# Vector-engine attention loop: on-chip column fetch interleaved with the segment scans, with keys and one-hots prepared one block ahead

A Trainium2 kernel in raw Bass, reviewed for correctness before it was run.

## The reference

~~~python
import numpy as np
import jax
import jax.numpy as jnp
def _softmax(x, axis=-1):
    return jax.nn.softmax(x, axis=axis)
def _gelu(x):
    return jax.nn.gelu(x, approximate=True)
def _silu(x):
    return jax.nn.silu(x)
def _sigmoid(x):
    return jax.nn.sigmoid(x)
def _layernorm(x, axis=-1, eps=1e-05):
    m = jnp.mean(x, axis=axis, keepdims=True)
    v = jnp.var(x, axis=axis, keepdims=True)
    return (x - m) / jnp.sqrt(v + eps)
def _scatter_add(tgt, idx, src, axis=0):
    return tgt.at[idx].add(src)
def _segment_sum(src, seg, n):
    return jax.ops.segment_sum(src, seg, n)
kernel_name = 'mk_gnn_resnorm_d2_gnn_r8_d99752'
def setup_inputs(seed: int=0):
    np.random.seed(seed)
    _w = jnp.asarray
    def _rec_inputs():
        import jax
        import jax.numpy as jnp
        _gk = jax.random.key(seed)
        x = -0.0009044 + 1 * jax.random.normal(jax.random.fold_in(_gk, 1), (12500, 32), jnp.float32)
        _s = jax.random.randint(jax.random.fold_in(_gk, 2), (200000,), 0, 12500, jnp.int32)
        _d = jax.random.randint(jax.random.fold_in(_gk, 3), (200000,), 0, 12500, jnp.int32)
        _loop = jnp.arange(12500, dtype=jnp.int32)
        src = jnp.concatenate([_s, _d, _loop])
        dst = jnp.concatenate([_d, _s, _loop])
        _o = jnp.argsort(dst, stable=True)
        src = src[_o]
        dst = dst[_o]
        edge_attr_32 = 0.000196303 + 1.00016 * jax.random.normal(jax.random.fold_in(_gk, 11), (412500, 32), jnp.float32)
        return (x, src, dst, edge_attr_32)
    x, src, dst, edge_attr_32 = _rec_inputs()
    def _L0_gnn_setup():
        import jax, jax.numpy as jnp
        import numpy as np
        N_NODES = 6250
        N_EDGES = 100000
        X_DIM = 32
        E_DIM = 32
        HID = 64
        OUT = 32
        key = jax.random.key(seed)
        ks = jax.random.split(key, 6)
        x = jax.random.normal(ks[0], (N_NODES, X_DIM), dtype=jnp.float32)
        edge_index = jax.random.randint(ks[1], (2, N_EDGES), 0, N_NODES, dtype=jnp.int64)
        edge_attr = jax.random.normal(ks[2], (N_EDGES, E_DIM), dtype=jnp.float32)
        in_dim = 2 * X_DIM + E_DIM
        W1 = jax.random.normal(ks[3], (in_dim, HID), dtype=jnp.float32) * (1.0 / np.sqrt(in_dim))
        b1 = jnp.zeros((HID,), dtype=jnp.float32)
        W2 = jax.random.normal(ks[4], (HID, OUT), dtype=jnp.float32) * (1.0 / np.sqrt(HID))
        b2 = jnp.zeros((OUT,), dtype=jnp.float32)
        return {'x': x, 'edge_index': edge_index, 'edge_attr': edge_attr, 'W1': W1, 'b1': b1, 'W2': W2, 'b2': b2}
    _L0_gnn_all = _L0_gnn_setup()
    _L0_gnn_in = {k: v for k, v in _L0_gnn_all.items() if k in ('W1', 'b1', 'W2', 'b2')}
    del _L0_gnn_all
    def _L1_gnn_setup():
        import jax, jax.numpy as jnp
        import numpy as np
        N_NODES = 12500
        N_EDGES = 400000
        D = 32
        def _gat(x, edge_index, W, att_s, att_d, bias, heads, ch, neg_slope):
            n = x.shape[0]
            h = (x @ W.T).reshape(n, heads, ch)
            a_s = (h * att_s[None]).sum(-1)
            a_d = (h * att_d[None]).sum(-1)
            src, dst = (edge_index[0], edge_index[1])
            logits = jax.nn.leaky_relu(a_s[src] + a_d[dst], neg_slope)
            m = jax.ops.segment_max(logits, dst, num_segments=n)
            m = jnp.where(jnp.isfinite(m), m, 0.0)
            ex = jnp.exp(logits - m[dst])
            denom = jax.ops.segment_sum(ex, dst, num_segments=n)
            alpha = ex / (denom[dst] + 1e-16)
            out = jax.ops.segment_sum(alpha[:, :, None] * h[src], dst, num_segments=n)
            return out.reshape(n, heads * ch) + bias
        key = jax.random.key(seed)
        ks = jax.random.split(key, 16)
        x = jax.random.normal(ks[0], (N_NODES, D), dtype=jnp.float32)
        edge_index = jax.random.randint(ks[1], (2, N_EDGES), 0, N_NODES, dtype=jnp.int64)
        s = 1.0 / np.sqrt(D)
        return {'x': x, 'edge_index': edge_index, 'W1': jax.random.normal(ks[2], (32, D), dtype=jnp.float32) * s, 'att_s1': jax.random.normal(ks[3], (2, 16), dtype=jnp.float32) * 0.05, 'att_d1': jax.random.normal(ks[4], (2, 16), dtype=jnp.float32) * 0.05, 'b1': jnp.full((32,), 0.1, dtype=jnp.float32), 'ea1': jnp.ones((1,), dtype=jnp.float32), 'W2': jax.random.normal(ks[5], (32, 32), dtype=jnp.float32) * s, 'att_s2': jax.random.normal(ks[6], (2, 16), dtype=jnp.float32) * 0.05, 'att_d2': jax.random.normal(ks[7], (2, 16), dtype=jnp.float32) * 0.05, 'b2': jnp.full((32,), 0.1, dtype=jnp.float32), 'W3': jax.random.normal(ks[8], (32, 32), dtype=jnp.float32) * s, 'att_s3': jax.random.normal(ks[9], (1, 32), dtype=jnp.float32) * 0.05, 'att_d3': jax.random.normal(ks[10], (1, 32), dtype=jnp.float32) * 0.05, 'b3': jnp.full((32,), 0.1, dtype=jnp.float32)}
    _L1_gnn_all = _L1_gnn_setup()
    _L1_gnn_in = {k: v for k, v in _L1_gnn_all.items() if k in ('W1', 'att_s1', 'att_d1', 'b1', 'ea1', 'W2', 'att_s2', 'att_d2', 'b2', 'W3', 'att_s3', 'att_d3', 'b3')}
    del _L1_gnn_all
    return {'x': x, 'src': src, 'dst': dst, 'edge_attr_32': edge_attr_32, 'L0_gnn_W1': _L0_gnn_in['W1'], 'L0_gnn_b1': _L0_gnn_in['b1'], 'L0_gnn_W2': _L0_gnn_in['W2'], 'L0_gnn_b2': _L0_gnn_in['b2'], 'L1_gnn_W1': _L1_gnn_in['W1'], 'L1_gnn_att_s1': _L1_gnn_in['att_s1'], 'L1_gnn_att_d1': _L1_gnn_in['att_d1'], 'L1_gnn_b1': _L1_gnn_in['b1'], 'L1_gnn_ea1': _L1_gnn_in['ea1'], 'L1_gnn_W2': _L1_gnn_in['W2'], 'L1_gnn_att_s2': _L1_gnn_in['att_s2'], 'L1_gnn_att_d2': _L1_gnn_in['att_d2'], 'L1_gnn_b2': _L1_gnn_in['b2'], 'L1_gnn_W3': _L1_gnn_in['W3'], 'L1_gnn_att_s3': _L1_gnn_in['att_s3'], 'L1_gnn_att_d3': _L1_gnn_in['att_d3'], 'L1_gnn_b3': _L1_gnn_in['b3']}
def reference(x, src, dst, edge_attr_32, L0_gnn_W1, L0_gnn_b1, L0_gnn_W2, L0_gnn_b2, L1_gnn_W1, L1_gnn_att_s1, L1_gnn_att_d1, L1_gnn_b1, L1_gnn_ea1, L1_gnn_W2, L1_gnn_att_s2, L1_gnn_att_d2, L1_gnn_b2, L1_gnn_W3, L1_gnn_att_s3, L1_gnn_att_d3, L1_gnn_b3):
    import jax
    import jax.numpy as jnp
    def _L0_gnn_ref(x, edge_index, edge_attr, W1, b1, W2, b2):
        import jax, jax.numpy as jnp
        import numpy as np
        N_NODES = 6250
        N_EDGES = 100000
        X_DIM = 32
        E_DIM = 32
        HID = 64
        OUT = 32
        num_nodes = x.shape[0]
        rol, col = (edge_index[0], edge_index[1])
        e_feat = jnp.concatenate([x[rol], x[col], edge_attr], axis=-1)
        h = jax.nn.relu(e_feat @ W1 + b1)
        v = h @ W2 + b2
        x_cand = jax.ops.segment_max(v, col, num_segments=num_nodes)
        return jnp.maximum(x_cand, x[:, -v.shape[-1]:])
    def _L1_gnn_ref(x, edge_index, W1, att_s1, att_d1, b1, ea1, W2, att_s2, att_d2, b2, W3, att_s3, att_d3, b3):
        import jax, jax.numpy as jnp
        import numpy as np
        N_NODES = 12500
        N_EDGES = 400000
        D = 32
        def _gat(x, edge_index, W, att_s, att_d, bias, heads, ch, neg_slope):
            n = x.shape[0]
            h = (x @ W.T).reshape(n, heads, ch)
            a_s = (h * att_s[None]).sum(-1)
            a_d = (h * att_d[None]).sum(-1)
            src, dst = (edge_index[0], edge_index[1])
            logits = jax.nn.leaky_relu(a_s[src] + a_d[dst], neg_slope)
            m = jax.ops.segment_max(logits, dst, num_segments=n)
            m = jnp.where(jnp.isfinite(m), m, 0.0)
            ex = jnp.exp(logits - m[dst])
            denom = jax.ops.segment_sum(ex, dst, num_segments=n)
            alpha = ex / (denom[dst] + 1e-16)
            out = jax.ops.segment_sum(alpha[:, :, None] * h[src], dst, num_segments=n)
            return out.reshape(n, heads * ch) + bias
        h = _gat(x, edge_index, W1, att_s1, att_d1, b1, heads=2, ch=16, neg_slope=0.01)
        scale = jnp.tanh(ea1)[0]
        scale = jnp.where(scale < 0.1, 1.0, scale)
        h = h * scale
        h = h + 0.05 * jax.lax.stop_gradient(h)
        h = jax.nn.elu(h)
        h = jnp.clip(h, -3.0, 3.0)
        h = _gat(h, edge_index, W2, att_s2, att_d2, b2, heads=2, ch=16, neg_slope=0.2)
        h = jax.nn.elu(h)
        h = jnp.clip(h, -3.0, 3.0)
        out = _gat(h, edge_index, W3, att_s3, att_d3, b3, heads=1, ch=32, neg_slope=0.2)
        return out
    edge_index = jnp.stack([src, dst])
    x = _layernorm(x + _L0_gnn_ref(x, edge_index, edge_attr_32, L0_gnn_W1, L0_gnn_b1, L0_gnn_W2, L0_gnn_b2), axis=-1)
    x = _layernorm(x + _L1_gnn_ref(x, edge_index, L1_gnn_W1, L1_gnn_att_s1, L1_gnn_att_d1, L1_gnn_b1, L1_gnn_ea1, L1_gnn_W2, L1_gnn_att_s2, L1_gnn_att_d2, L1_gnn_b2, L1_gnn_W3, L1_gnn_att_s3, L1_gnn_att_d3, L1_gnn_b3), axis=-1)
    return x
_drawn_inputs = setup_inputs
def setup_inputs(seed=0):
    import zlib
    import numpy as np
    out = dict(_drawn_inputs(seed))
    spreads = {'L0_gnn_b1': (0.0, 0.1),
     'L0_gnn_b2': (0.0, 0.1),
     'L1_gnn_b1': (0.10000000149011612, 0.6),
     'L1_gnn_b2': (0.10000000149011612, 0.6),
     'L1_gnn_b3': (0.10000000149011612, 0.6)}
    factors = {'L1_gnn_att_d1': 200.0,
     'L1_gnn_att_s2': 55.376,
     'L1_gnn_att_d2': 200.0,
     'L1_gnn_att_s3': 200.0,
     'L1_gnn_att_d3': 200.0}
    for name, (base, spread) in spreads.items():
        noise = np.random.default_rng([zlib.crc32(name.encode()), seed]).standard_normal(out[name].shape)
        drawn = base * np.exp(spread * noise) if base else spread * noise
        out[name] = jnp.asarray(drawn.astype(out[name].dtype))
    for name, factor in factors.items():
        out[name] = (out[name] * factor).astype(out[name].dtype)
    return out
~~~

## The kernel before

This version passed the check below.

Parts that the change does not touch are left out, as marked.

~~~python
import concourse.bass as bass
from concourse import mybir
from contextlib import ExitStack
F32 = mybir.dt.float32
BF16 = mybir.dt.bfloat16
F16 = mybir.dt.float16
F32R = mybir.dt.float32r
I32 = mybir.dt.int32
ALU = mybir.AluOpType
ACT = mybir.ActivationFunctionType
X = mybir.AxisListType.X
P = 128
LOW = -3.0e38
ROUND = 12582912.0
def gnn_program(nc, x, src, dst, edge, w1, b1, w2, b2, gat, ea1, out):
    N, D = x.shape
    E = src.shape[0]
    HID = w1.shape[1]
    COLS = -(-E // P)
    EP = P * COLS
    REAL = E - (P - 1) * COLS
    NCOL = -(-N // P)
    NP = P * NCOL
    NREAL = N - (P - 1) * NCOL
    CB = 64
    NB = COLS // CB
    TAIL = COLS - NB * CB
    ROUNDS = NB // 2
    assert NB == 2 * ROUNDS and 0 < TAIL and REAL > (NB - 1) * CB and REAL < NB * CB
    assert 0 < NREAL < NCOL and EP + NP < 1 << 24
    GW = 4
    GB = CB // GW
    GT = -(-TAIL // GW)
    HW = 18
    ROW = 2 * HW
    KD = ROW + 2
    KG = 15
    PG = CB - KG
    C1 = 14
    C2 = NCOL // C1
    FG = 2 * (HW - 1)
    RE, RT, RS = 3, 2, 4
    assert NCOL == C1 * C2 and C1 * FG <= 512 and C2 * P <= 1024 and KG >= RS
    def before_reuse(i, n0, ring):
        if i < ring:
            if isinstance(n0, int) and n0 == 0:
# ... lines 47 to 50 left out
    OH = 16
    OHN = COLS // OH
    OHT = COLS - OHN * OH
    NQ = -(-NCOL // 4)
    QUARTERS = [(0, 28), (28, 56), (56, 84), (84, NCOL)]
    EARLY = 16
    ZW = 586
    assert EARLY % 2 == 0 and all(c0 % 4 == 0 for c0, _ in QUARTERS)
    assert COLS % 11 == 0 and 2 * COLS == 11 * ZW
    LOADS = 7 + 3 * 6
    SLOPES = [0.01, 0.2, 0.2]
    xd_d = nc.dram_tensor("xd_d", (EP + NP, D), F32, kind="Internal").ap()
    xs_d = nc.dram_tensor("xs_d", (EP, D), F32, kind="Internal").ap()
    ad_d = nc.dram_tensor("ad_d", (EP + NP, 2), F32, kind="Internal").ap()
    scan0_d = nc.dram_tensor("scan0_d", (EP, D), F32, kind="Internal").ap()
    scan_d = nc.dram_tensor("scan_d", (EP, ROW), F32, kind="Internal").ap()
    table_d = nc.dram_tensor("table_d", (NP, ROW), F32, kind="Internal").ap()
    adn_d = nc.dram_tensor("adn_d", (NP, 2), F32, kind="Internal").ap()
    xd_v = xd_d[0:EP, :].rearrange("(p j) f -> p j f", p=P)
    ad_v = ad_d[0:EP, :].rearrange("(p j) h -> p j h", p=P)
    recs_d = [nc.dram_tensor(f"recs{i}_d", (EP, 3), F32, kind="Internal").ap() for i in range(3)]
    edge_s = nc.dram_tensor("edge_s", (EP, D), F32, kind="Internal").ap()
    xs_v = xs_d.rearrange("(p j) f -> p j f", p=P)
    scan0_v = scan0_d.rearrange("(p j) f -> p j f", p=P)
    scan_v = scan_d.rearrange("(p j) f -> p j f", p=P)
    ctx = ExitStack()
    with ctx:
        def sb(name, shape, dt=F32):
            return ctx.enter_context(nc.sbuf_tensor(name, shape, dt))
        def sem(name):
            return ctx.enter_context(nc.semaphore(name))
        src_i = sb("src_i", [P, COLS], I32)
        def over(name, tensor_at, shape, dt):
            return nc.alloc_sbuf_tensor_at(name, shape, dt, offset=tensor_at)
        dst_at = -(-nc.sbuf_base // 32) * 32
        dst_f = sb("dst_f", [P, COLS])
        onehot_e = [dst_f[:, i * C2 * P // 2:(i + 1) * C2 * P // 2].bitcast(BF16) for i in range(RE)]
        oht = over("onehot_t", dst_at + RE * C2 * P * 2, [P, RT, C2 * P], F32R)
        onehot_t = [oht[:, i, :] for i in range(RT)]
        assert RE * C2 * P * 2 + RT * C2 * P * 4 <= COLS * 4
        keys = sb("keys", [P, NB, KG])
        c1s = sb("c1s", [P, NB, KG])
        key_b = sb("key_b", [P, KG])
        iota_key = sb("iota_key", [P, C2 * P], F16)
        iota_c1 = sb("iota_c1", [P, C1])
        ident_b = sb("ident_b", [P, P], BF16)
        index = sb("index", [P, 2, CB], I32)
        same = sb("same", [P, COLS])
        reset = sb("reset", [P, COLS])
        adf = sb("adf", [P, COLS, 2])
        hi_f = adf[:, :, :].rearrange("p j h -> p (j h)")[:, 0:COLS]
        lo_f = adf[:, :, :].rearrange("p j h -> p (j h)")[:, COLS:2 * COLS]
        ring0_at = -(-nc.sbuf_base // 32) * 32
        ring0 = sb("ring0", [P, 2 * 3 * CB * D])
        slot0 = [ring0[:, k * 3 * CB * D:(k + 1) * 3 * CB * D].rearrange("p (j f) -> p j f", f=3 * D)
                 for k in range(2)]
        work = ring0[:, 0:4 * NQ * D].rearrange("p (c f) -> p c f", f=D)
        work2 = ring0[:, 4 * NQ * D:8 * NQ * D].rearrange("p (c f) -> p c f", f=D)
        tab = ring0[:, 2 * NCOL * FG:2 * NCOL * FG + 4 * NQ * ROW].rearrange("p (c f) -> p c f", f=ROW)
        assert 8 * NQ * D <= 2 * NCOL * FG and 2 * NCOL * FG + 4 * NQ * ROW <= 6 * CB * D
        parts = over("parts", ring0_at, [P, 2, NCOL * FG], F32R)
# ... lines 112 to 116 left out
        OHB = OH * (P + NCOL)
        onehot = [ringg[:, ZW + k * OHB // 2:ZW + (k + 1) * OHB // 2].bitcast(BF16) for k in range(2)]
        oh_hi = [o[:, 0:OH * P].rearrange("p (j n) -> p j n", n=P) for o in onehot]
        oh_lo = [o[:, OH * P:OHB].rearrange("p (j n) -> p j n", n=NCOL) for o in onehot]
        recs = ring0[:, 0:3 * COLS].rearrange("p (j r) -> p j r", r=3)
        sort_mem = ringg[:, ZW:ZW + 4 * P + 3 * P + D + 8]
        base, cnt = (sort_mem[:, i * 2 * P:(i + 1) * 2 * P].rearrange("p (m d) -> p m d", m=2) for i in range(2))
        oh_s, upper_b, ones_b = (sort_mem[:, (8 + i) * P // 2:(9 + i) * P // 2].bitcast(BF16) for i in range(3))
        places = sort_mem[:, 11 * P // 2:13 * P // 2]
        erow = sort_mem[:, 7 * P:7 * P + D]
        key = sort_mem[:, 7 * P + D:7 * P + D + 8]
        ones_f = sb("ones_f", [P, P])
        rec = sb("rec", [P, 3])
        pos_i = sb("pos_i", [P, 1], I32)
        flag_i = sb("flag_i", [1, 1], I32)
        digits = sb("digits", [P, 2, OH], BF16)
        xt_sb = sb("xt_sb", [P, 2, 512])
        picked = xt_sb[:, :, :].rearrange("p a n -> p (a n)")[:, 0:2 * C1 * FG].rearrange("p (a n) -> p a n", a=2)
        h_sb = sb("h_sb", [2 * HID, 2, 256])
        onehot_c1 = h_sb[:, :, :].rearrange("p a n -> p (a n)")[:, 0:KG * C1].rearrange("p (i c) -> p i c", c=C1)
        iota_ki = xt_sb[:, :, :].rearrange("p a n -> p (a n)").bitcast(I32)[:, 0:C2 * P]
        same_b = sb("same_b", [P, CB])
        reset_b = sb("reset_b", [P, CB])
        fillc = sb("fillc", [P, D])
        maxc = sb("maxc", [P, ROW])
        lg = sb("lg", [P, 2, CB])
        mx = sb("mx", [P, 2, CB + 1])
        ex_in = sb("ex_in", [P, 2, 2, CB])
        ex = sb("ex", [P, 2, 2, CB])
        sumc = sb("sumc", [P, ROW])
        x1 = sb("x1", [P, 4 * NQ, D])
        xn = x1[:, 0:NCOL, :]
        nd_all = sb("nd_all", [P, 2 * CB * D])
        nd = nd_all[:, 0:NCOL * ROW].rearrange("p (c f) -> p c f", f=ROW)
        stage = [nd_all[:, k * CB * D:(k + 1) * CB * D].rearrange("p (j f) -> p j f", f=D) for k in range(2)]
        adt = sb("adt", [P, 4 * NQ, 2])
        deg = sb("deg", [P, NCOL])
        cum = sb("cum", [P, NCOL])
# ... lines 155 to 207 left out
        psum = ctx.enter_context(nc.psum_tensor("psum", [P, 8 * 512], F32))
# ... lines 209 to 331 left out
        def _(sp):
            sp.wait_ge(s_pads, 1)
            for rows, n, part in split_rows(dst, COLS, REAL):
                sp.dma_start(hi_f.bitcast(I32)[rows, 0:n], part).then_inc(s_dst, 16)
            for rows, n, part in split_rows(src, COLS, REAL):
                sp.dma_start(src_i[rows, 0:n], part).then_inc(s_src, 16)
            sp.dma_start(prev_i[1:P, :], dst[COLS - 1:E:COLS].unsqueeze(1),
                         allow_slow_non_contiguous=True).then_inc(s_prev, 16)
            xn_flat = xn.rearrange("p c f -> p (c f)")
            for rows, n, part in split_rows(x.rearrange("n f -> (n f)"), NCOL * D, NREAL * D):
                sp.dma_start(xn_flat[rows, 0:n], part).then_inc(s_x, 16)
            sp.wait_ge(s_flag, 1)
            unsorted = sp.value_load(flag_i[0:1, 0:1], min_val=0, max_val=1)
            with sp.If(unsorted > 0):
# ... lines 346 to 360 left out
                sp.dma_start(prev_f[1:P, :], recs_d[2][COLS - 1:EP - 1:COLS, 0:1],
                             allow_slow_non_contiguous=True).then_inc(s_back, 16)
                sp.wait_ge(s_sorted, 1)
            sp.wait_ge(s_wcs, 1)
# ... lines 365 to 375 left out
            def load_parts(edge, b, k, j0):
                n = CB if b < NB else TAIL
                for rows in (slice(0, 112), slice(112, P - 1)):
                    flat = edge[0:(P - 1) * COLS, :].rearrange("(p j) f -> p j f", j=COLS)
                    sp.dma_start(slot0[k][rows, 0:n, 2 * D:3 * D], flat[rows, j0:j0 + n, :]).then_inc(s_ed[k], 16)
                real = min(max(REAL - j0, 0), n)
                if real:
                    first = (P - 1) * COLS + j0
                    sp.dma_start(slot0[k][P - 1:P, 0:real, 2 * D:3 * D],
                                 edge[first:first + real, :].rearrange("(p j) f -> p j f", p=1)).then_inc(s_ed[k], 16)
            def load_spread(k, j0, n):
                sp.dma_start(spread[k][:, 0:n, :], xd_v[:, bass.ds(j0, n), :]).then_inc(s_xd[k], 16)
            def load_sources(k, j0, n, stored):
                sp.wait_ge(s_xst[k], stored)
                sp.dma_start(slot0[k][:, 0:n, 0:D], xs_v[:, bass.ds(j0, n), :]).then_inc(s_xl[k], 16)
            def whole_columns(table):
                return bass.AP(tensor=table.tensor, offset=0, ap=[[COLS * D, P], [D, (NB - 1) * CB], [1, D]])
            def load_whole(k, j0):
                from_edges(lambda table: sp.dma_start(slot0[k][:, :, 2 * D:3 * D], whole_columns(table)[:, bass.ds(j0, CB), :])
                           .then_inc(s_ed[k], 16))
            def store_max(k, j0, n, done):
                sp.wait_ge(s_max, done)
                sp.dma_start(scan0_v[:, bass.ds(j0, n), :], spread[k][:, 0:n, :]).then_inc(s_st0[k], 16)
            load_whole(0, 0)
# ... lines 400 to 456 left out
        def _(pool):
# ... lines 458 to 500 left out
            def gather(table, k, j0, n, blocks, row, signal):
# ... lines 502 to 504 left out
                for j in range(n):
                    gather_one(row(j), table, index[:, k, j:j + 1], signal)
            def gather_one(rows, table, index, signal):
                pool.indirect_dma_start(out=rows, out_offset=None, in_=table,
                                        in_offset=bass.IndirectOffsetOnAxis(ap=index, axis=0)).then_inc(signal, 16)
            def scatter_one(table, index, rows, signal):
                pool.indirect_dma_start(out=table, out_offset=bass.IndirectOffsetOnAxis(ap=index, axis=0),
                                        in_=rows, in_offset=None).then_inc(signal, 16)
            def join_and_fetch(n_fix, scanned, width):
                gather_one(fix[:, 0:width], scanned, fe_i[:, :], s_fixg)
# ... lines 515 to 520 left out
            def put_away(k, j0, n, gathered):
                pool.wait_ge(s_xs[k], gathered)
                pool.sem_inc(s_begun, 1)
                pool.dma_start(xs_v[:, bass.ds(j0, n), :], stage[k][:, 0:n, :]).then_inc(s_xst[k], 16)
            def fetch(k, j0, n, blocks, gathered, stored):
                if stored is not None:
                    pool.wait_ge(s_xst[k], stored)
                gather(x, k, j0, n, blocks, lambda j: stage[k][:, j, :], s_xs[k])
                if gathered is not None:
# ... lines 530 to 532 left out
            fetch(1, CB, CB, 1, 16 * CB, None)
            def rounds(first, last):
                with pool.Fori(first, last) as r:
                    fetch(0, r * (2 * CB), CB, r * 2, r * (16 * CB), r * 16)
# ... lines 537 to 546 left out
            put_away(0, NB * CB, TAIL, ROUNDS * 16 * CB + 16 * TAIL)
            pool.wait_ge(s_st0[0], 16 * (ROUNDS + 1))
            pool.wait_ge(s_st0[1], 16 * ROUNDS)
            join_and_fetch(1, scan0_d, D)
            for l in range(3):
# ... lines 552 to 561 left out
                with pool.Fori(1, ROUNDS) as r:
                    for k in range(2):
                        pool.wait_ge(s_st[l][k], r * 16)
                        gather(table_d, k, r * (2 * CB) + k * CB, PG, r * 2 + (done + k),
                               lambda j: slotg[k][:, j, :], s_g[l][k])
                pool.wait_ge(s_st[l][0], 16 * ROUNDS)
                gather(table_d, 0, NB * CB, TAIL, done + NB, lambda j: slotg[0][:, j, :], s_g[l][0])
                pool.wait_ge(s_st[l][0], 16 * (ROUNDS + 1))
                pool.wait_ge(s_st[l][1], 16 * ROUNDS)
                join_and_fetch(l + 2, scan_d, ROW)
        @block.tensor
        def _(pe):
            pe.wait_ge(s_const, 1)
            pe.wait_ge(s_viol, 1)
            pe.matmul(flag_ps, viol[:, :], onesn[:, 0:1], start=True, stop=True).then_inc(s_violp, 1)
            pe.wait_ge(s_flag, 1)
            unsorted = pe.value_load(flag_i[0:1, 0:1], min_val=0, max_val=1)
            with pe.If(unsorted > 0):
                pe.wait_ge(s_cntd, 1)
                pe.matmul(total_ps, ones_f[:, :], cnt, start=True, stop=True).then_inc(s_totd, 1)
                for m in range(2):
                    with pe.Fori(0, COLS) as t:
                        pe.wait_ge(s_ohs, t + (m * COLS + 1))
                        pe.matmul(rank_ps, upper_b, oh_s, start=True, stop=True)
                        pe.matmul(add_ps, ones_b, oh_s, start=True, stop=True).then_inc(s_rank, 1)
            pe.wait_ge(s_w, 16 * LOADS)
            for l in range(3):
                last = pe.matmul(wc_ps[:, l, :], gw_sb[:, l, :], pick[:, l, :], start=True, stop=True)
            last.then_inc(s_wc, 1)
            def count(m, k, n, first=False, final=False):
                pe.wait_ge(s_oh, m)
                for j in range(n):
# ... lines 594 to 604 left out
            pe.wait_ge(s_tot, 1)
            pe.matmul(before_ps, upper[:, :], tot[:, :], start=True, stop=True).then_inc(s_bef, 1)
            def block0(k, use, base, blocks, n, attrs=None):
                groups = -(-n // GW)
                pe.wait_ge(s_xl[k], use)
                pe.wait_ge(s_ed[k], use if attrs is None else attrs)
                pe.wait_ge(s_fill, blocks + 1)
                for i in range(groups + 2):
                    if i < groups:
# ... lines 614 to 621 left out
                    if 1 <= i <= groups:
                        g = i - 1
                        pe.wait_ge(s_tc, (0 if base is None else base) + (g + 1))
                        if base is not None:
                            pe.wait_ge(s_hr, base + (g - 1))
# ... lines 627 to 632 left out
                    if i >= 2:
                        g = i - 2
                        pe.wait_ge(s_hr, (0 if base is None else base) + (g + 1))
                        if g == 0 and base is not None:
                            pe.wait_ge(s_max, blocks)
                        for q in range(2):
                            j = GW * g + 2 * q
# ... lines 640 to 662 left out
            def table(l, q):
# ... lines 664 to 667 left out
                for i in [*groups, groups[-1] + 1]:
# ... lines 669 to 673 left out
                    if i - 1 in groups:
# ... lines 675 to 678 left out
                        pe.matmul(h_ps[n % 2][:, 0:4 * KD], xt_sb[:, n % 2, 0:P], wd_sb[:, l, :],
                                  start=True, stop=True).then_inc(s_np, 1)
            def fetch_block(n0):
                def transposes(i):
                    pe.wait_ge(s_ohe, n0 + (i + 1))
                    past = before_reuse(i, n0, RT)
                    if past is not None:
# ... lines 686 to 691 left out
                for i in range(KG):
                    if i + 1 < KG:
                        transposes(i + 1)
                    pe.wait_ge(s_ohc, n0 + (i + 1))
                    past = before_reuse(i, n0, RS)
                    if past is not None:
# ... lines 698 to 717 left out
        def _(act):
# ... lines 719 to 721 left out
            for h in range(2):
                half = slice(h * HID, (h + 1) * HID)
                act.dma_start(w2_sb[half, h * D:(h + 1) * D], w2).then_inc(s_w, 16)
                act.dma_start(b1_sb[half, :], b1.unsqueeze(1), allow_slow_non_contiguous=True).then_inc(s_w, 16)
            act.dma_start(b2_sb[:, :], b2.partition_broadcast(P)).then_inc(s_w, 16)
            act.dma_start(ea_sb[:, :], ea1.partition_broadcast(P)).then_inc(s_w, 16)
            for l, (w, att_s, att_d, b) in enumerate(gat):
# ... lines 729 to 731 left out
                for h in range(2):
                    rows = slice(16 * h, 16 * h + 16) if heads == 2 else slice(0, D)
                    head = h if heads == 2 else 0
                    for column, att in ((h * HW + HW - 1, att_s), (ROW + h, att_d)):
                        act.dma_start(pick[rows, l, column:column + 1], att[head, :].unsqueeze(1),
                                          allow_slow_non_contiguous=True).then_inc(s_w, 16)
            act.wait_ge(s_zs, 1)
            act.dma_start(xd_v.rearrange("p (a j) f -> p a (j f)", j=11),
                          zeros[:, 0:11 * D].unsqueeze(1).broadcast_to([P, COLS // 11, 11 * D])).then_inc(s_zero, 16)
            act.dma_start(ad_v.rearrange("p j h -> p (j h)").rearrange("p (a z) -> p a z", z=ZW),
                          zeros.unsqueeze(1).broadcast_to([P, 11, ZW])).then_inc(s_zero, 16)
            def block0(base, n):
                groups = -(-n // GW)
                for i in range(groups + 1):
                    if i < groups:
                        act.wait_ge(s_t, (0 if base is None else base) + (i + 1))
                        if base is not None:
                            act.wait_ge(s_h, base + (i - 1))
# ... lines 750 to 752 left out
                    if i >= 1:
                        g = i - 1
                        act.wait_ge(s_h, (0 if base is None else base) + (g + 1))
                        if base is not None:
                            act.wait_ge(s_vp, base + (g - 1))
# ... lines 758 to 785 left out
            for l in range(3):
# ... lines 787 to 790 left out
                        serve(work2[:, c0:c1, :], work2[:, c0:c1, :], ACT.Exp)
                    if q:
                        copy_nodes(l, q - 1)
                copy_nodes(l, len(QUARTERS) - 1)
                done = l * (NB + 1)
                def exps(blocks, n):
                    act.wait_ge(s_exin, blocks)
                    act.activation(ex[:, :, :, 0:n], ex_in[:, :, :, 0:n], ACT.Exp).then_inc(s_ex, 1)
                def copies(n0, columns):
                    for i in columns:
                        act.wait_ge(s_oht, n0 + (i + 1))
                        past = before_reuse(i, n0, RT)
                        if past is not None:
                            act.wait_ge(s_sel, past)
                        act.activation(onehot_t[i % RT], oht_ps[i % RT], ACT.Copy).then_inc(s_ohc, 1)
                first = l * NB * KG
                copies(first, range(KG))
                for b in range(2):
                    copies(first + (b + 1) * KG, range(2))
                    exps(done + b + 1, CB)
                    copies(first + (b + 1) * KG, range(2, KG))
                with act.Fori(1, ROUNDS - 1) as r:
                    for k in range(2):
                        copies(r * (2 * KG) + (first + (k + 1) * KG), range(2))
                        exps(r * 2 + (done + k + 1), CB)
                        copies(r * (2 * KG) + (first + (k + 1) * KG), range(2, KG))
                copies(first + (NB - 1) * KG, range(2))
                exps(done + NB - 1, CB)
                copies(first + (NB - 1) * KG, range(2, KG))
                exps(done + NB, CB)
                exps(done + NB + 1, TAIL)
                act.wait_ge(s_tein, l + 1)
                act.activation(te[:, :, :], te_in[:, :, :], ACT.Exp).then_inc(s_te, 1)
                act.wait_ge(s_fein, l + 1)
                act.activation(fe[:, :, :], fe_in[:, :, :], ACT.Exp).then_inc(s_fe, 1)
            for c0, c1 in QUARTERS:
                norm_parts(c0, c1)
        @block.vector
        def _(dve):
            count = [0]
            def mark(ins):
                count[0] += 1
                ins.then_inc(s_v, 1)
            def link(ins):
                mark(ins)
                dve.wait_ge(s_v, count[0])
            tt, ts, stt = dve.tensor_tensor, dve.tensor_scalar, dve.scalar_tensor_tensor
# ... lines 838 to 873 left out
            with dve.If(unsorted > 0):
# ... lines 875 to 885 left out
                for m, (digits_m, values) in enumerate(((lo_f, NCOL), (hi_f, P))):
                    with dve.Fori(0, values) as d:
                        dve.tensor_copy(key[:, 0:1], iota_b[:, bass.ds(d, 1)]).then_inc(s_dig, 1)
                        dve.wait_ge(s_dig, d * 3 + (m * NCOL * 3 + 1))
                        ts(reset[:, :], digits_m, key[:, 0:1], None, ALU.is_equal).then_inc(s_dig, 1)
                        dve.wait_ge(s_dig, d * 3 + (m * NCOL * 3 + 2))
                        dve.reduce_sum(cnt[:, m, bass.ds(d, 1)], reset[:, :], X).then_inc(s_dig, 1)
# ... lines 893 to 899 left out
                STEP = 9
                for m in range(2):
                    with dve.Fori(0, COLS) as t:
# ... lines 903 to 909 left out
                        of = key[:, 1:2] if m == 0 else key[:, 0:1]
                        ts(oh_s, iota_b[:, :], of, None, ALU.is_equal).then_inc(s_ohs, 1)
                        dve.wait_ge(s_rank, t + (m * COLS + 1))
                        run(tt(places, rank_ps, base[:, m, :], ALU.add))
# ... lines 914 to 928 left out
            def onehots(m, k, j0, n, wait):
                if wait is not None:
                    dve.wait_ge(s_cnt, wait)
                dve.tensor_copy(digits[:, 0, 0:n], hi_f[:, bass.ds(j0, n)])
# ... lines 933 to 993 left out
            link(tt(sc[:, 2:3], sc[:, 2:3], sc[:, 0:1], ALU.add))
            def fill(k, j0, n, use, blocks):
                dve.wait_ge(s_xd[k], use)
                dve.tensor_copy(same_b[:, 0:n], same[:, bass.ds(j0, n)]).then_inc(s_fs, 1)
                dve.wait_ge(s_fs, blocks * 2 + 1)
                for f in range(D):
                    last = dve.tensor_tensor_scan(slot0[k][:, 0:n, D + f], same_b[:, 0:n], spread[k][:, 0:n, f],
                                                  fillc[:, f:f + 1], ALU.mult, ALU.add)
                last.then_inc(s_fill, 1)
                dve.wait_ge(s_fill, blocks + 1)
                dve.tensor_copy(fillc[:, :], slot0[k][:, n - 1, D:2 * D]).then_inc(s_fs, 1)
                dve.wait_ge(s_fs, blocks * 2 + 2)
            def maxima(k, j0, n, groups, blocks):
                dve.tensor_copy(reset_b[:, 0:n], reset[:, bass.ds(j0, n)]).then_inc(s_ms, 1)
                dve.wait_ge(s_ms, blocks * 2 + 1)
                dve.wait_ge(s_vp, groups)
                for f in range(D):
                    last = dve.tensor_tensor_scan(spread[k][:, 0:n, f], reset_b[:, 0:n], v_ps[:, 0:n, f],
                                                  maxc[:, f:f + 1], ALU.add, ALU.max)
                last.then_inc(s_ms, 1)
                dve.wait_ge(s_ms, blocks * 2 + 2)
                dve.tensor_copy(maxc[:, 0:D], spread[k][:, n - 1, :]).then_inc(s_max, 1)
                dve.wait_ge(s_max, blocks + 1)
            fill(0, 0, CB, 16, 0)
            with dve.Fori(0, ROUNDS - 1) as r:
# ... lines 1019 to 1088 left out
            def take_table(l, q):
                c0, c1 = QUARTERS[q]
                for g in range(c0 // 4, -(-c1 // 4)):
# ... lines 1092 to 1094 left out
                    dve.tensor_copy(tab[:, 4 * g:4 * g + 4, :], prod[:, :, 0:ROW])
                    dve.tensor_copy(adt[:, 4 * g:4 * g + 4, :], prod[:, :, ROW:KD]).then_inc(s_npc, 1)
                dve.wait_ge(s_npc, n + 1)
                dve.memset(tab[:, c0:c1, 0:ROW:HW], 1.0).then_inc(s_tab, 1)
            for l in range(3):
                for q in range(len(QUARTERS)):
# ... lines 1101 to 1103 left out
                        finish(l - 1, q)
                    if q:
                        take_table(l, q - 1)
                take_table(l, len(QUARTERS) - 1)
                mark(dve.memset(mx[:, :, 0:1], 0.0))
                link(dve.memset(sumc[:, :], 0.0))
                heads = [t.rearrange("p (c k) -> p c k", k=HW - 1) for t in (parts[:, 0, :], parts[:, 1, :])]
                features = tab[:, 0:NCOL, :].rearrange("p c (h k) -> p (c h) k", h=2)[:, :, 1:HW]
                cut = nd_all[:, 0:NCOL * FG].rearrange("p (c k) -> p c k", k=HW - 1)
                link(ts(cut.bitcast(I32), features.bitcast(I32), -(1 << 12), None, ALU.bitwise_and))
                link(dve.tensor_copy(heads[0], cut))
                link(tt(heads[1], features, heads[0].bitcast(F32), ALU.subtract))
                dve.wait_ge(s_adf, 16 * (l + 1))
                for h in range(2):
                    mark(dve.tensor_tensor_scan(adf[:, :, h], same[:, :], adf[:, :, h], 0.0, ALU.mult, ALU.add))
                dve.wait_ge(s_v, count[0])
                done = l * (NB + 1)
                STEPS = 7
                first = l * NB * KG
                def ohe(n0, i):
                    past = before_reuse(i, n0, RE)
                    if past is not None:
                        dve.wait_ge(s_oht, past)
                    ts(onehot_e[i % RE], iota_key[:, :], key_b[:, i:i + 1], None, ALU.is_equal).then_inc(s_ohe, 1)
                def one_block(v, b):
                    if isinstance(b, int):
                        return v[:, b, :]
                    return v[:, bass.ds(b, 1), :].rearrange("p b j -> p (b j)")
                def begin_fetch(b, n0):
                    dve.tensor_copy(key_b[:, :], one_block(keys, b)).then_inc(s_keys, 1)
                    tt(onehot_c1[:, :, :], iota_c1[:, :].unsqueeze(1).broadcast_to([P, KG, C1]),
                       one_block(c1s, b).unsqueeze(2).broadcast_to([P, KG, C1]), ALU.is_equal).then_inc(s_keys, 1)
                    dve.wait_ge(s_keys, (b + l * NB) * 2 + 2)
                    for i in range(RE):
                        ohe(n0, i)
                def end_fetch(n0, k, stored):
                    if stored is not None:
                        dve.wait_ge(s_st[l][k], stored)
                    dve.memset(slotg[k][:, PG:CB, 0:ROW:HW], 1.0)
                    for i in range(KG):
                        dve.wait_ge(s_sel, n0 + (i + 1))
                        past = before_reuse(i, n0, 2)
                        if past is not None:
                            dve.wait_ge(s_row, past)
                        prod = sel_ps[i % RS].rearrange("p (c f) -> p c f", f=FG)
                        mine = picked[:, i % 2, :].rearrange("p (c f) -> p c f", f=FG)
                        tt(mine, prod, onehot_c1[:, i, :].unsqueeze(2).broadcast_to([P, C1, FG]),
                           ALU.mult).then_inc(s_pick, 1)
                        if i + RE < KG:
                            ohe(n0, i + RE)
                        dve.wait_ge(s_pick, n0 + (i + 1))
                        dve.reduce_sum(slotg[k][:, PG + i, :].rearrange("p (h k) -> p h k", h=2)[:, :, 1:HW],
                                       picked[:, i % 2, :].rearrange("p (c h k) -> p h k c", c=C1, h=2),
                                       X).then_inc(s_row, 1)
                def blockg(k, j0, n, use, blocks, rows_in=None):
                    own = [0]
                    def chain(ins):
                        own[0] += 1
                        ins.then_inc(s_own, 1)
                        dve.wait_ge(s_own, blocks * STEPS + own[0])
                    rows = slotg[k][:, 0:n, :]
                    logit = rows[:, :, HW - 1:ROW:HW].rearrange("p j h -> p h j")
                    dve.wait_ge(s_g[l][k], use)
                    if rows_in is not None:
                        dve.wait_ge(s_row, rows_in)
                    chain(tt(lg[:, :, 0:n], logit, adf[:, bass.ds(j0, n), :].rearrange("p j h -> p h j"), ALU.add))
                    chain(stt(lg[:, :, 0:n], lg[:, :, 0:n], SLOPES[l], lg[:, :, 0:n], ALU.mult, ALU.max))
                    dve.tensor_copy(reset_b[:, 0:n], reset[:, bass.ds(j0, n)]).then_inc(s_own, 1)
                    own[0] += 1
                    dve.wait_ge(s_own, blocks * STEPS + own[0])
                    for h in range(2):
                        last = dve.tensor_tensor_scan(mx[:, h, 1:n + 1], reset_b[:, 0:n], lg[:, h, 0:n],
                                                      mx[:, h, 0:1], ALU.add, ALU.max)
                    chain(last)
                    tt(ex_in[:, 1, :, 0:n], lg[:, :, 0:n], mx[:, :, 1:n + 1], ALU.subtract)
                    dve.tensor_copy(rows[:, :, HW - 1:ROW:HW].rearrange("p j h -> p h j"), mx[:, :, 1:n + 1])
                    chain(tt(ex_in[:, 0, :, 0:n], mx[:, :, 0:n],
                             reset_b[:, 0:n].unsqueeze(1).broadcast_to([P, 2, n]), ALU.add))
                    tt(ex_in[:, 0, :, 0:n], ex_in[:, 0, :, 0:n], mx[:, :, 1:n + 1], ALU.subtract).then_inc(s_exin, 1)
                    dve.wait_ge(s_ex, blocks + 1)
                    parts = rows.rearrange("p j (h k) -> p j h k", h=2)[:, :, :, 0:HW - 1]
                    weights = ex[:, 1, :, 0:n].rearrange("p h j -> p j h").unsqueeze(3).broadcast_to([P, n, 2, HW - 1])
                    chain(tt(parts, parts, weights, ALU.mult))
                    for h in range(2):
                        for c in range(h * HW, h * HW + HW - 1):
                            last = dve.tensor_tensor_scan(rows[:, :, c], ex[:, 0, h, 0:n], rows[:, :, c],
                                                          sumc[:, c:c + 1], ALU.mult, ALU.add)
                    chain(last)
                    assert own[0] == STEPS
                    dve.tensor_copy(mx[:, :, 0:1], mx[:, :, n:n + 1])
                    dve.tensor_copy(sumc[:, :], rows[:, n - 1, :]).then_inc(s_sum, 1)
                    dve.wait_ge(s_sum, blocks + 1)
                def window(r, k):
                    n1 = r * (2 * KG) + (first + (k + 1) * KG)
                    begin_fetch(r * 2 + (k + 1), n1)
                    blockg(k, r * (2 * CB) + k * CB, CB, (r + 1) * (16 * PG), r * 2 + (done + k), n1)
                    end_fetch(n1, 1 - k, (r + k) * 16 if not (isinstance(r, int) and r + k == 0) else None)
                begin_fetch(0, first)
                end_fetch(first, 0, None)
                window(0, 0)
                window(0, 1)
                with dve.Fori(1, ROUNDS - 1) as r:
                    for k in range(2):
                        window(r, k)
                window(ROUNDS - 1, 0)
                blockg(1, (NB - 1) * CB, CB, ROUNDS * 16 * PG, done + NB - 1, first + NB * KG)
                blockg(0, NB * CB, TAIL, ROUNDS * 16 * PG + 16 * TAIL, done + NB)
                dve.tensor_copy(mrep[:, :].rearrange("p (h k) -> p h k", h=2),
                                sumc[:, HW - 1:ROW:HW].unsqueeze(2).broadcast_to([P, 2, HW])).then_inc(s_tail, 1)
                dve.wait_ge(s_tailt, l + 2)
                mark(dve.tensor_copy(wm_t[:, :], t_ps[0][0:ROW, P:2 * P]))
                link(dve.tensor_copy(m_t[:, :], t_ps[0][0:ROW, 2 * P:3 * P]))
                link(dve.tensor_tensor_scan(mi_t[:, 1:P + 1], wm_t[:, :], m_t[:, :], 0.0, ALU.add, ALU.max))
                mark(tt(te_in[:, 0, :], mi_t[:, 0:P], wm_t[:, :], ALU.add))
                link(tt(te_in[:, 1, :], m_t[:, :], mi_t[:, 1:P + 1], ALU.subtract))
                tt(te_in[:, 0, :], te_in[:, 0, :], mi_t[:, 1:P + 1], ALU.subtract).then_inc(s_tein, 1)
                dve.wait_ge(s_te, l + 2)
                link(tt(m_t[:, :], te[:, 1, :], t_ps[0][0:ROW, 0:P], ALU.mult))
                dve.tensor_tensor_scan(si_t[:, 1:P + 1], te[:, 0, :], m_t[:, :], 0.0, ALU.mult, ALU.add).then_inc(s_car, 1)
                dve.wait_ge(s_cart, l + 2)
                dve.wait_ge(s_fixg, 16 * (l + 2))
                mark(dve.tensor_copy(cs[:, :], t_ps[1][:, 0:ROW]))
                link(ts(cm[:, :], t_ps[1][:, 64 + HW - 1:64 + ROW:HW], cmask[:, 0:1], None, ALU.add))
# ... lines 1227 to 1236 left out
_INS = ['x', 'src', 'dst', 'edge_attr_32', 'L0_gnn_W1', 'L0_gnn_b1', 'L0_gnn_W2', 'L0_gnn_b2', 'L1_gnn_W1',
        'L1_gnn_att_s1', 'L1_gnn_att_d1', 'L1_gnn_b1', 'L1_gnn_ea1', 'L1_gnn_W2', 'L1_gnn_att_s2',
        'L1_gnn_att_d2', 'L1_gnn_b2', 'L1_gnn_W3', 'L1_gnn_att_s3', 'L1_gnn_att_d3', 'L1_gnn_b3']
def kernel(**inputs):
# ... lines 1241 to 1246 left out
    for name in _INS:
        v = _np.ascontiguousarray(inputs[name])
        arrays[f"in_{name}"] = v
        a[name] = nc.dram_tensor(f"in_{name}", v.shape, _mybir.dt.from_np(v.dtype), kind="ExternalInput").ap()
    out = nc.dram_tensor("out_0", a['x'].shape, _mybir.dt.float32, kind="ExternalOutput").ap()
# ... lines 1252 to 1257 left out
~~~

## The change

In each attention layer, 15 of a block's 64 source rows are selected on chip with one-hot matmuls, and the rest are gathered by DMA. The change issues the next block's first three one-hots at the end of the current block. It also spreads columns 0 to 6 of the fetch between the exponent wait and the 34 weighted-sum scans, so TensorE and ScalarE keep working while VectorE scans. `key_b` and `onehot_c1` become two deep so that both blocks' keys are live, and ScalarE copies three transposes instead of two before each exponential.

~~~diff
--- before.py
+++ after.py
@@ -89,9 +89,9 @@
         onehot_t = [oht[:, i, :] for i in range(RT)]
         assert RE * C2 * P * 2 + RT * C2 * P * 4 <= COLS * 4
         keys = sb("keys", [P, NB, KG])
         c1s = sb("c1s", [P, NB, KG])
-        key_b = sb("key_b", [P, KG])
+        key_b = sb("key_b", [P, 2, KG])
         iota_key = sb("iota_key", [P, C2 * P], F16)
         iota_c1 = sb("iota_c1", [P, C1])
         ident_b = sb("ident_b", [P, P], BF16)
         index = sb("index", [P, 2, CB], I32)
@@ -132,9 +132,10 @@
         digits = sb("digits", [P, 2, OH], BF16)
         xt_sb = sb("xt_sb", [P, 2, 512])
         picked = xt_sb[:, :, :].rearrange("p a n -> p (a n)")[:, 0:2 * C1 * FG].rearrange("p (a n) -> p a n", a=2)
         h_sb = sb("h_sb", [2 * HID, 2, 256])
-        onehot_c1 = h_sb[:, :, :].rearrange("p a n -> p (a n)")[:, 0:KG * C1].rearrange("p (i c) -> p i c", c=C1)
+        onehot_c1 = h_sb[:, :, :].rearrange("p a n -> p (a n)")[:, 0:2 * KG * C1].rearrange(
+            "p (a i c) -> p a i c", a=2, c=C1)
         iota_ki = xt_sb[:, :, :].rearrange("p a n -> p (a n)").bitcast(I32)[:, 0:C2 * P]
         same_b = sb("same_b", [P, CB])
         reset_b = sb("reset_b", [P, CB])
         fillc = sb("fillc", [P, D])
@@ -805,19 +806,19 @@
                         act.activation(onehot_t[i % RT], oht_ps[i % RT], ACT.Copy).then_inc(s_ohc, 1)
                 first = l * NB * KG
                 copies(first, range(KG))
                 for b in range(2):
-                    copies(first + (b + 1) * KG, range(2))
+                    copies(first + (b + 1) * KG, range(3))
                     exps(done + b + 1, CB)
-                    copies(first + (b + 1) * KG, range(2, KG))
+                    copies(first + (b + 1) * KG, range(3, KG))
                 with act.Fori(1, ROUNDS - 1) as r:
                     for k in range(2):
-                        copies(r * (2 * KG) + (first + (k + 1) * KG), range(2))
+                        copies(r * (2 * KG) + (first + (k + 1) * KG), range(3))
                         exps(r * 2 + (done + k + 1), CB)
-                        copies(r * (2 * KG) + (first + (k + 1) * KG), range(2, KG))
-                copies(first + (NB - 1) * KG, range(2))
+                        copies(r * (2 * KG) + (first + (k + 1) * KG), range(3, KG))
+                copies(first + (NB - 1) * KG, range(3))
                 exps(done + NB - 1, CB)
-                copies(first + (NB - 1) * KG, range(2, KG))
+                copies(first + (NB - 1) * KG, range(3, KG))
                 exps(done + NB, CB)
                 exps(done + NB + 1, TAIL)
                 act.wait_ge(s_tein, l + 1)
                 act.activation(te[:, :, :], te_in[:, :, :], ACT.Exp).then_inc(s_te, 1)
@@ -1118,45 +1119,44 @@
                     mark(dve.tensor_tensor_scan(adf[:, :, h], same[:, :], adf[:, :, h], 0.0, ALU.mult, ALU.add))
                 dve.wait_ge(s_v, count[0])
                 done = l * (NB + 1)
                 STEPS = 7
+                SPACE = 5
                 first = l * NB * KG
-                def ohe(n0, i):
+                def ohe(n0, m, i):
                     past = before_reuse(i, n0, RE)
                     if past is not None:
                         dve.wait_ge(s_oht, past)
-                    ts(onehot_e[i % RE], iota_key[:, :], key_b[:, i:i + 1], None, ALU.is_equal).then_inc(s_ohe, 1)
+                    ts(onehot_e[i % RE], iota_key[:, :], key_b[:, m, i:i + 1], None,
+                       ALU.is_equal).then_inc(s_ohe, 1)
                 def one_block(v, b):
                     if isinstance(b, int):
                         return v[:, b, :]
                     return v[:, bass.ds(b, 1), :].rearrange("p b j -> p (b j)")
-                def begin_fetch(b, n0):
-                    dve.tensor_copy(key_b[:, :], one_block(keys, b)).then_inc(s_keys, 1)
-                    tt(onehot_c1[:, :, :], iota_c1[:, :].unsqueeze(1).broadcast_to([P, KG, C1]),
+                def keys_of(b, m):
+                    dve.tensor_copy(key_b[:, m, :], one_block(keys, b)).then_inc(s_keys, 1)
+                    tt(onehot_c1[:, m, :, :], iota_c1[:, :].unsqueeze(1).broadcast_to([P, KG, C1]),
                        one_block(c1s, b).unsqueeze(2).broadcast_to([P, KG, C1]), ALU.is_equal).then_inc(s_keys, 1)
                     dve.wait_ge(s_keys, (b + l * NB) * 2 + 2)
-                    for i in range(RE):
-                        ohe(n0, i)
-                def end_fetch(n0, k, stored):
-                    if stored is not None:
-                        dve.wait_ge(s_st[l][k], stored)
-                    dve.memset(slotg[k][:, PG:CB, 0:ROW:HW], 1.0)
-                    for i in range(KG):
+                def columns(n0, k, wanted, ahead=True):
+                    for i in wanted:
                         dve.wait_ge(s_sel, n0 + (i + 1))
                         past = before_reuse(i, n0, 2)
                         if past is not None:
                             dve.wait_ge(s_row, past)
                         prod = sel_ps[i % RS].rearrange("p (c f) -> p c f", f=FG)
                         mine = picked[:, i % 2, :].rearrange("p (c f) -> p c f", f=FG)
-                        tt(mine, prod, onehot_c1[:, i, :].unsqueeze(2).broadcast_to([P, C1, FG]),
+                        tt(mine, prod, onehot_c1[:, k, i, :].unsqueeze(2).broadcast_to([P, C1, FG]),
                            ALU.mult).then_inc(s_pick, 1)
                         if i + RE < KG:
-                            ohe(n0, i + RE)
+                            ohe(n0, k, i + RE)
+                        elif ahead:
+                            ohe(n0 + KG, 1 - k, i + RE - KG)
                         dve.wait_ge(s_pick, n0 + (i + 1))
                         dve.reduce_sum(slotg[k][:, PG + i, :].rearrange("p (h k) -> p h k", h=2)[:, :, 1:HW],
                                        picked[:, i % 2, :].rearrange("p (c h k) -> p h k c", c=C1, h=2),
                                        X).then_inc(s_row, 1)
-                def blockg(k, j0, n, use, blocks, rows_in=None):
+                def blockg(k, j0, n, use, blocks, rows_in=None, meanwhile=None):
                     own = [0]
                     def chain(ins):
                         own[0] += 1
                         ins.then_inc(s_own, 1)
@@ -1179,34 +1179,47 @@
                     dve.tensor_copy(rows[:, :, HW - 1:ROW:HW].rearrange("p j h -> p h j"), mx[:, :, 1:n + 1])
                     chain(tt(ex_in[:, 0, :, 0:n], mx[:, :, 0:n],
                              reset_b[:, 0:n].unsqueeze(1).broadcast_to([P, 2, n]), ALU.add))
                     tt(ex_in[:, 0, :, 0:n], ex_in[:, 0, :, 0:n], mx[:, :, 1:n + 1], ALU.subtract).then_inc(s_exin, 1)
+                    if meanwhile is not None:
+                        meanwhile([0])
                     dve.wait_ge(s_ex, blocks + 1)
                     parts = rows.rearrange("p j (h k) -> p j h k", h=2)[:, :, :, 0:HW - 1]
                     weights = ex[:, 1, :, 0:n].rearrange("p h j -> p j h").unsqueeze(3).broadcast_to([P, n, 2, HW - 1])
                     chain(tt(parts, parts, weights, ALU.mult))
-                    for h in range(2):
-                        for c in range(h * HW, h * HW + HW - 1):
-                            last = dve.tensor_tensor_scan(rows[:, :, c], ex[:, 0, h, 0:n], rows[:, :, c],
-                                                          sumc[:, c:c + 1], ALU.mult, ALU.add)
+                    sums = [(h, h * HW + c) for h in range(2) for c in range(HW - 1)]
+                    for i, (h, c) in enumerate(sums):
+                        if meanwhile is not None and i and i % SPACE == 0:
+                            meanwhile([i // SPACE])
+                        last = dve.tensor_tensor_scan(rows[:, :, c], ex[:, 0, h, 0:n], rows[:, :, c],
+                                                      sumc[:, c:c + 1], ALU.mult, ALU.add)
                     chain(last)
                     assert own[0] == STEPS
                     dve.tensor_copy(mx[:, :, 0:1], mx[:, :, n:n + 1])
                     dve.tensor_copy(sumc[:, :], rows[:, n - 1, :]).then_inc(s_sum, 1)
                     dve.wait_ge(s_sum, blocks + 1)
-                def window(r, k):
+                def window(r, k, ahead=True):
                     n1 = r * (2 * KG) + (first + (k + 1) * KG)
-                    begin_fetch(r * 2 + (k + 1), n1)
-                    blockg(k, r * (2 * CB) + k * CB, CB, (r + 1) * (16 * PG), r * 2 + (done + k), n1)
-                    end_fetch(n1, 1 - k, (r + k) * 16 if not (isinstance(r, int) and r + k == 0) else None)
-                begin_fetch(0, first)
-                end_fetch(first, 0, None)
+                    if ahead:
+                        keys_of(r * 2 + (k + 2), k)
+                    if not (isinstance(r, int) and r + k == 0):
+                        dve.wait_ge(s_st[l][1 - k], (r + k) * 16)
+                    dve.memset(slotg[1 - k][:, PG:CB, 0:ROW:HW], 1.0)
+                    blockg(k, r * (2 * CB) + k * CB, CB, (r + 1) * (16 * PG), r * 2 + (done + k), n1,
+                           lambda wanted: columns(n1, 1 - k, wanted, ahead))
+                    columns(n1, 1 - k, range(-(-2 * (HW - 1) // SPACE), KG), ahead)
+                keys_of(0, 0)
+                keys_of(1, 1)
+                for i in range(RE):
+                    ohe(first, 0, i)
+                dve.memset(slotg[0][:, PG:CB, 0:ROW:HW], 1.0)
+                columns(first, 0, range(KG))
                 window(0, 0)
                 window(0, 1)
                 with dve.Fori(1, ROUNDS - 1) as r:
                     for k in range(2):
                         window(r, k)
-                window(ROUNDS - 1, 0)
+                window(ROUNDS - 1, 0, ahead=False)
                 blockg(1, (NB - 1) * CB, CB, ROUNDS * 16 * PG, done + NB - 1, first + NB * KG)
                 blockg(0, NB * CB, TAIL, ROUNDS * 16 * PG + 16 * TAIL, done + NB)
                 dve.tensor_copy(mrep[:, :].rearrange("p (h k) -> p h k", h=2),
                                 sumc[:, HW - 1:ROW:HW].unsqueeze(2).broadcast_to([P, 2, HW])).then_inc(s_tail, 1)
~~~

## The check

The check is the build for the chip, then a run in the instruction-level simulator with its race detector on. The run must end, and the outputs must be finite and agree with the reference within bounds. The ways it can end:

A. it passes
B. a data race: two accesses to the same memory (SBUF, PSUM or DRAM) that nothing orders, a PSUM bank conflict among them
C. a semaphore race: a wait that different increments can meet, or an increment or clear that is not ordered with a wait and can change what the wait sees
D. deadlock or hang: instructions wait on each other for ever, whether the build finds the cycle, the simulator stops, or the run times out
E. NaN or inf turns up in an output or on the way
F. wrong values: finite, but they differ from the reference by more than the check allows
G. a read of memory that was never written or still holds another tile's data, or an access out of bounds
H. the build refuses the kernel: no space, an operand or instruction that the hardware rules do not allow, or a check of the builder such as low-precision accumulation
I. the chip stops the program with an error

## The review, before the run

Sizes: COLS=3223, NB=50, TAIL=23, ROUNDS=25, KG=15, PG=49, C1=14, C2=7, FG=34. The body of `before_reuse` is partly hidden. It is read here as returning at most `n0` for `i < ring`.

**Deadlock between VectorE, TensorE and ScalarE (most risk).** In a window with fetch base n1, VectorE signals `s_exin` and then runs column 0, which waits for `s_sel` n1+1.
- Selection 0 needs transposes 0 and 1 and ScalarE copy 0. One-hots 0, 1 and 2 were issued at columns 12, 13 and 14 of the preceding block, so nothing is owed by VectorE.
- ScalarE runs `copies(..., range(3))` before `exps`. Copy 2 needs transpose 2 (one-hot 2, copy 0) and selection 0. None of these needs column 0, so `s_ex` arrives.
- A fourth early copy would need one-hot 3, which column 0 issues after `s_exin`. Three is safe.
- Copies 3 to 14 follow `exps`. Transpose i+1 needs a one-hot issued at column i-2, and the bank of selection 4 needs only column 0 retired.
- At column 12, `ohe(n0 + KG, 1 - k, 0)` waits at most for `s_oht` n0+15. Transpose 14 needs one-hot 14 (column 11) and copy 12, and TensorE issues it before selection 13. No cycle.

**Columns covered once.** `sums` has 34 entries. `i % SPACE == 0` with i nonzero gives 5 to 30, so columns 1 to 6. Column 0 comes earlier, and the remainder starts at `-(-2 * (HW - 1) // SPACE)` = 7.

**`s_keys`.** Calls run 0 and 1 before the windows, 2 and 3 in the peeled windows, 4 to 49 in r=1..23, and none in the last window. That is 50 calls of two increments, matching `(b + l * NB) * 2 + 2`. The largest dynamic index is 49.

**`s_ohe`.** Items stay sequential. The last window passes `ahead=False`, so 750 are issued per layer.

**Parity.** Block b uses half b%2. The window fetches block 2r+k+1 with half 1-k, and prepares block 2r+k+2 in half k.

**Reuse of `key_b` and `onehot_c1`.** Half k was last read in the preceding window. The last one-hot is covered by the wait for `s_sel` of item 14, and the last pick by `dve.wait_ge(s_pick, n0 + (i + 1))`. The `s_keys` wait orders write before read.

**`onehot_e`, `onehot_t`, `oht_ps`, `sel_ps`.** The rings are unchanged. KG is a multiple of RE, so next-block item i reuses the slot of item 12+i, covered by the `s_oht` wait. TensorE running ahead is still held by `s_ohc` and by its wait for the preceding block's picks before it rewrites a bank.

**Earlier memset of `slotg[1-k]`.** It waits for `(r + k) * 16`. Slot 1 has stored r blocks when k=0; slot 0 has stored r+1 when k=1. The store depends on an `s_sum` from the preceding window. Rows 49 to 63 are disjoint from the gathered rows 0 to 48, and the next `blockg` waits for a later `s_row`. Window (0,0) has no such wait, as before; the preceding layer's stores are ordered through Pool and `s_fixg`.

**Interleaving with the scans.** Columns touch `picked` and `slotg[1-k]`; scans touch `slotg[k]`, `ex` and `sumc`. `chain` still counts seven steps. The next `exps` waits for a later `s_exin`, so `ex` is not overwritten early.

**Shapes and space.** `onehot_c1` takes 420 of the 512 floats in `h_sb`, whose first-layer readers finished before the last `s_vp`. `key_b` grows by 60 bytes per partition. Arithmetic and accumulation order are unchanged.

**Least trusted place.** The VectorE/ScalarE order around `meanwhile([0])` and `range(3)` deserves least trust, followed by the hidden SP store loop, which must issue each store without waiting for the next block. Pool's double buffering uses the same store signal, which supports that reading. Another hidden alias of `h_sb` or a nearly full SBUF cannot be excluded.

Chances: A 0.86, B 0.04, C 0.01, D 0.04, E 0.005, F 0.02, G 0.01, H 0.01, I 0.005.

Forecast: A.

## The result

The version passed the check.

## Which parts matter

Each of these was run through the same check:

- the change without its part at lines 93 to 136 (from `key_b = sb("key_b", [P, KG])`) of the kernel before: was refused by the build ("IndexError: too many indices for AP: access pattern is 2-dimensional, but 3 were indexed /   line 1265, in kernel: gnn_program(nc, a['x'], a['src'], a['dst'], a['edge_attr_32'], a['L0_gnn_W1'], a['L0_gnn_b1'], /   line 828, in gnn_program: @block.vector")

## Why

The run passed with the race detector on. The one run with a part left out shows only that the new depth and the new indexing belong together. The rest is traced from the code.

**VectorE against ScalarE around the exponent.** In `blockg` the order on VectorE is the `s_exin` signal, `meanwhile([0])`, then `dve.wait_ge(s_ex, blocks + 1)`.
- On ScalarE the order is `copies(..., range(3))`, then `exps`.
- Copies 0 to 2 need one-hots 0 to 2. The preceding block's columns 12 to 14 issued these through `ohe(n0 + KG, 1 - k, i + RE - KG)`, or `ohe(first, 0, i)` for the first block.
- Column 0 needs selection 0, hence copy 0 and, by TensorE's order, transpose 1. None of these waits for `s_ex`.
- Slip (not run): `range(5)` before `exps`. Copy 4 stands before `exps` on ScalarE and needs one-hot 4. Column 1 issues that after the `s_ex` wait on VectorE. VectorE would wait for `exps`, ScalarE for one-hot 4, and neither would move.

**Two blocks of keys alive at once.** `keys_of(r * 2 + (k + 2), k)` runs before the columns of block 2r+k+1.
- Those columns use half 1-k, the parity of their block. Only the one-hots issued ahead, at columns 12 to 14, use half k.
- Half k was last used one window earlier, or in the opening fetch for window (0, 0). Its last one-hot precedes selection 14, for which VectorE waited. Its last pick is closed by `dve.wait_ge(s_pick, n0 + (i + 1))`.
- Slip (not run): with a single half, the early key write would replace keys that one-hots 3 to 14 still need. VectorE would use the wrong block's keys.
- The run without the wider declarations never got that far. The build stopped with "too many indices for AP: access pattern is 2-dimensional, but 3 were indexed".

**Counts per layer.**
- `keys_of` runs for blocks 0 and 1, then 2 and 3, then 4 to 49 in the loop. That is 50 calls of two increments, as `(b + l * NB) * 2 + 2` assumes.
- One-hots number 3 at the start, 15 in the opening fetch, 15 in each of 48 windows and 12 in the last window: 750, which is NB times KG. `ahead=False` keeps the last window from issuing three extra.

**Each column once.** The 34 scans call `meanwhile` at i = 5, 10, ..., 30, giving columns 1 to 6. Column 0 came earlier, and `range(-(-2 * (HW - 1) // SPACE), KG)` starts at 7. Rounding down (not run) would repeat column 6, and `s_pick` and `s_row` would run ahead of their waits.

**The earlier memset.** `dve.wait_ge(s_st[l][1 - k], (r + k) * 16)` now precedes `blockg`.
- Slot 1 has stored r blocks when k is 0, and slot 0 has stored r+1 when k is 1. Each store belongs to a block whose sums are already finished.
- Window (0, 0) has no such wait. In later layers VectorE has passed `s_fixg` in the preceding layer's tail, and Pool issues that fetch only after waiting for both slots' stores.

**Scans and columns interleaved.** Columns write `picked`, `slotg[1-k]` and, through `ohe`, `onehot_e`. Scans use `slotg[k]`, `ex` and `sumc`. The next `exps` needs a later `s_exin`, so `ex` stays valid through the longer stretch.

**Not settled.** Much of `before_reuse`, of TensorE's `fetch_block` and of SP's store loop is left out above. No run removed the parity, the three early copies or the moved wait singly. No timing is shown, so any gain is unknown.

## On a chip

The handshakes in the code compare semaphore values, so a different engine speed on a chip should not change their order, but no chip run and no timing is shown. The Trainium skill's page "PSUM — Partial Sum Buffer" says that two engines in one bank and quadrant at once raise an error rather than wait; the bank layout of `oht_ps` and `sel_ps` is left out above, so that point rests on the simulator's pass.

## The review in hindsight

The forecast was right. The deciding step was to place the three early one-hots: "One-hots 0, 1 and 2 were issued at columns 12, 13 and 14 of the preceding block, so nothing is owed by VectorE." With that, ScalarE's three copies before `exps` need no one-hot that VectorE issues in the same window. The counts of 50 key calls and 750 one-hots settled the totals of `s_keys` and `s_ohe`.

One sentence, true as far as it goes, suggests the margin in the wrong place: "A fourth early copy would need one-hot 3, which column 0 issues after `s_exin`. Three is safe." What matters is the later `dve.wait_ge(s_ex, blocks + 1)`. `meanwhile([0])` stands before it and issues one-hot 3, so a fourth early copy (not run) would still be served. The fifth, needing one-hot 4 from column 1, is the first that could close a cycle. The verdict on `range(3)` is unaffected.

## What to carry to other kernels

When work is moved into the gap between a signal and the wait for its answer, list what the other engine does before it answers. Check that each item needs only work that stands before the wait, and that this work does not itself wait for the answer; the limit is the wait, not the signal. When preparation moves one block ahead, check the parity of every index, the reuse of each half and the count at the last trip, and change the declaration together with its uses: here the build refused the uses without the wider declaration.
